# A change to a kernel

A Trainium2 kernel in Tile for eight cores. Each change is traced through the code before it is run; then its result is given, and at the end why.

## The inputs

From the reference program:

~~~python
kernel_name = 'mk_adj_ffn_d2_adj_256_c34b57'
~~~

The reference program's inputs, by name, type and shape, before any split over the cores:

~~~text
x: bfloat16 [3327, 256]
adj: bfloat16 [3327, 3327]
L0_gnn_W: bfloat16 [256, 256]
L0_ffn_Wg: bfloat16 [8, 256]
L0_ffn_bg: bfloat16 [8]
L0_ffn_W1: bfloat16 [8, 1024, 256]
L0_ffn_b1: bfloat16 [8, 1024]
L0_ffn_W2: bfloat16 [8, 256, 1024]
L0_ffn_b2: bfloat16 [8, 256]
L1_gnn_W: bfloat16 [256, 256]
L1_gnn_b: bfloat16 [256]
L1_ffn_ln_w: bfloat16 [256]
L1_ffn_ln_b: bfloat16 [256]
L1_ffn_W: bfloat16 [256, 256]
L1_ffn_b: bfloat16 [256]
~~~

## The kernel

This version passes the check below.

~~~python
import concourse.bass as bass
import concourse.tile as tile
from concourse import mybir
from concourse.masks import make_identity
ACT = mybir.ActivationFunctionType
ALU = mybir.AluOpType
AX = mybir.AxisListType
BF = mybir.dt.bfloat16
HF = mybir.dt.float16
F32 = mybir.dt.float32
I32 = mybir.dt.int32
N = 3327
NP = 3328
PAD = 3224
L = 416
T = 832
Q = 104
KT = 26
EPS = 1e-5
RG = [list(range(8))]
MAGIC = 1594964096.0
K1 = -2.253598286535116
K0 = 2.2827170399537615
def input_shard_spec():
    c = ("core_a", "core_b", "hbm")
    return {"L0_ffn_W1": (c, None, None), "L0_ffn_W2": (c, None, None)}
def kernel(tc, ins, outs):
    nc = tc.nc
    V, S_, G_, PE = nc.vector, nc.scalar, nc.gpsimd, nc.tensor
    out = outs[0]
    pid = nc.partition_id()
    off = pid * Q
    off3 = nc.s_assert_within(off + 3 * T - (pid + 1) // 8, 0, N - Q, skip_runtime_bounds_check_because="pid < 8")
    def mm(o, l, r, start, stop):
        PE.matmul(o, l, r, start=start, stop=stop, skip_group_check=True)
    def allgather(dst, src, pattern, **sizes):
        with tc.collective(replica_groups=RG, shared_outs=[dst], sems=1) as cc:
            inc = cc.remote_dma_broadcast_einops(
                dst, src, remote_sem=cc.sems[0], repeat=pattern, sizes=sizes or None)
            cc.wait_inc(cc.sems[0], inc, acquire=[dst])
    def rsqrt(pool, o, x, shape, name):
        y = pool.tile(shape, F32, name=name + "y")
        z = pool.tile(shape, F32, name=name + "z")
        V.tensor_scalar(y[:].bitcast(I32), x.bitcast(I32), -0.5, MAGIC, ALU.mult, ALU.add)
        V.tensor_tensor(z[:], y[:], y[:], ALU.mult)
        V.tensor_tensor(z[:], z[:], x, ALU.mult)
        V.scalar_tensor_tensor(z[:], z[:], K1, z[:], ALU.add, ALU.mult)
        V.scalar_tensor_tensor(o, z[:], K0, y[:], ALU.add, ALU.mult)
    with tc.sbuf_pool(name="const", bufs=1) as C:
        ib = C.tile([128, 128], BF, name="ib")
        make_identity(nc, ib[:])
        ih = C.tile([128, 128], HF, name="ih")
        V.tensor_copy(ih[:], ib[:])
        i01 = C.tile([128, 128], HF, name="i01")
        V.tensor_scalar(i01[:], ib[:], 0.01, None, ALU.mult)
        if32 = C.tile([128, 128], F32, name="if32")
        V.tensor_copy(if32[:], ib[:])
        oneb = C.tile([1, 128], BF, name="oneb")
        V.memset(oneb[:], 1.0)
        xl = C.tile([Q, 4, 256], BF, name="xl")
        x = ins["x"]
        AP_ = tc.sbuf_pool(name="apool", bufs=1)
        A_pool = AP_.__enter__()
        A = A_pool.tile([Q, 4, NP], BF, name="A")
        adj = ins["adj"]
        for t in range(4):
            o = off + t * T if t < 3 else off3
            nc.sync.dma_start(out=A[:, t, 0:PAD], in_=adj[bass.ds(o, Q), 0:PAD])
            nc.sync.dma_start(out=A[:, t, PAD + 1:NP], in_=adj[bass.ds(o, Q), PAD:N])
            V.memset(A[:, t, PAD:PAD + 1], 0.0)
            S_.dma_start(out=xl[:, t, :], in_=x[bass.ds(o, Q), :])
        WP_ = tc.sbuf_pool(name="wraw", bufs=1)
        WP = WP_.__enter__()
        w1s = WP.tile([128, 8, 256], BF, name="w1s")
        w2s = WP.tile([128, 2, 1024], BF, name="w2s")
        S_.dma_start(out=w1s[:], in_=ins["L0_ffn_W1"][0].rearrange("(b p) d -> p b d", p=128))
        S_.dma_start(out=w2s[:], in_=ins["L0_ffn_W2"][0].rearrange("(b p) d -> p b d", p=128))
        wsm = {}
        for nm in ("L0_gnn_W", "L1_gnn_W", "L1_ffn_W"):
            wsm[nm] = WP.tile([128, 2, 256], BF, name=nm + "s")
            G_.dma_start(out=wsm[nm][:], in_=ins[nm].rearrange("(b p) d -> p b d", p=128))
        wg = WP.tile([8, 256], BF, name="wg")
        G_.dma_start(out=wg[:], in_=ins["L0_ffn_Wg"][:, :])
        bg = C.tile([1, 8], BF, name="bg")
        G_.dma_start(out=bg[:], in_=ins["L0_ffn_bg"][None, :])
        b1s = WP.tile([64, 128], BF, name="b1s")
        G_.dma_start(out=b1s[:], in_=ins["L0_ffn_b1"].rearrange("e (b p) -> (e b) p", p=128))
        b2 = C.tile([8, 256], BF, name="b2")
        G_.dma_start(out=b2[:], in_=ins["L0_ffn_b2"][:, :])
        vec = WP.tile([128, 2, 2], BF, name="vec")
        G_.dma_start(out=vec[:, 0, :], in_=ins["L1_gnn_b"].rearrange("(h p) -> p h", p=128))
        G_.dma_start(out=vec[:, 1, :], in_=ins["L1_ffn_ln_b"].rearrange("(h p) -> p h", p=128))
        fb = C.tile([1, 256], BF, name="fb")
        G_.dma_start(out=fb[:], in_=ins["L1_ffn_b"][None, :])
        lnw = WP.tile([128, 256], BF, name="lnw")
        G_.dma_start(out=lnw[:], in_=ins["L1_ffn_ln_w"][None, :].broadcast_to([128, 256]))
        mrow = WP.tile([1, NP], F32, name="mrow")
        G_.memset(mrow[:], 1.0)
        G_.memset(mrow[:, PAD:PAD + 1], 0.0)
        mdram = nc.dram_tensor("mask_dram", [NP], F32)
        G_.dma_start(out=mdram[None, :], in_=mrow[:])
        mask = C.tile([Q, 4], F32, name="mask")
        nc.sync.dma_start(out=mask[:], in_=mdram[:].rearrange("(t c) -> t c", t=4)[:, bass.ds(off, Q)].rearrange("t q -> q t"))
        WA = C.tile([128, 8, 4096], BF, name="WA")
        wown = WP.tile([128, 4096], BF, name="wown")
        w0T = C.tile([128, 2, 256], BF, name="w0T")
        w1gT = C.tile([128, 2, 256], BF, name="w1gT")
        wfT = WP.tile([128, 2, 256], BF, name="wfT")
        wpT = C.tile([128, 2, 256], HF, name="wpT")
        wgT = C.tile([128, 2, 8], BF, name="wgT")
        b1 = C.tile([128, 64], F32, name="b1")
        cB = C.tile([128, 256], F32, name="cB")
        bcol = C.tile([128, 2], F32, name="bcol")
        V.tensor_copy(bcol[:], vec[:, 0, :])
        AT = C.tile([128, KT, L], BF, name="AT")
        G = C.tile([128, KT, 258], HF, name="G")
        with tc.psum_pool(name="psT", bufs=3) as PT, tc.psum_pool(name="psM", bufs=1) as PM:
            for i in range(4):
                pt = PT.tile([128, 8, 128], BF, name="pt", tag="pt")
                for j in range(8):
                    b = (i % 2) * 8 + j
                    if i < 2:
                        PE.transpose(pt[:, j, :], w1s[:, j, i * 128:(i + 1) * 128], ib[:])
                    else:
                        PE.transpose(pt[:, j, :], w2s[:, b % 2, (b // 2) * 128:(b // 2 + 1) * 128], ib[:])
                (V.tensor_copy if i % 2 else S_.copy)(
                    wown[:, i * 1024:(i + 1) * 1024], pt[:].rearrange("p a b -> p (a b)"))
            allgather(WA[:], wown[:], "R p f -> S p R f")
            deg = C.tile([Q, 4], F32, name="deg")
            junk = WP.tile([Q, NP], BF, name="junk")
            for t in range(4):
                av = A[:, t, :].rearrange("q (p k) -> q k p", k=KT)
                for g, (k0, k1) in enumerate(((0, 9), (9, 18), (18, 26))):
                    pt = PT.tile([128, 9, Q], BF, name="pa", tag="pt")
                    for k in range(k0, k1):
                        PE.transpose(pt[:, k - k0, :], av[:, k], ib[:Q, :Q])
                    eng = V.tensor_copy if (g + t) % 2 else S_.copy
                    eng(AT[:, k0:k1, t * Q:(t + 1) * Q], pt[:, :k1 - k0, :])
                if t % 2:
                    V.tensor_reduce(deg[:, t:t + 1], A[:, t, :], AX.X, ALU.add)
                else:
                    S_.activation(junk[:], A[:, t, :], ACT.Copy, accum_out=deg[:, t:t + 1])
            def tr4(dst, src, idt, dt):
                pt = PT.tile([128, 2, 2, 128], dt, name="pw", tag="pt")
                for kh in range(2):
                    for ob in range(2):
                        PE.transpose(pt[:, kh, ob, :], src[:, ob, kh * 128:(kh + 1) * 128], idt)
                V.tensor_copy(dst[:].rearrange("p k f -> p (k f)"), pt[:].rearrange("p a b c -> p (a b c)"))
            tr4(w0T, wsm["L0_gnn_W"], ib[:], BF)
            tr4(w1gT, wsm["L1_gnn_W"], ib[:], BF)
            tr4(wfT, wsm["L1_ffn_W"], ib[:], BF)
            wps = WP.tile([128, 2, 256], F32, name="wps")
            wph = WP.tile([128, 2, 256], HF, name="wph")
            rm = WP.tile([128, 2], F32, name="rm")
            for h in range(2):
                V.tensor_tensor(wps[:, h, :], wsm["L1_ffn_W"][:, h, :], lnw[:], ALU.mult)
            V.tensor_reduce(rm[:], wps[:], AX.X, ALU.add)
            V.tensor_scalar(rm[:], rm[:], 1.0 / 256, None, ALU.mult)
            for h in range(2):
                V.tensor_scalar(wph[:, h, :], wps[:, h, :], rm[:, h:h + 1], None, ALU.subtract)
            tr4(wpT, wph, ih[:], HF)
            pt = PT.tile([128, 2, 32], BF, name="pg", tag="pt")
            for kh in range(2):
                PE.transpose(pt[:, kh, 0:8], wg[:, kh * 128:(kh + 1) * 128], ib[:8, :8])
            V.tensor_copy(wgT[:], pt[:, :, 0:8])
            pt = PT.tile([128, 64], BF, name="pb", tag="pt")
            PE.transpose(pt[:], b1s[:], ib[:64, :64])
            V.tensor_copy(b1[:], pt[:])
            pc = PM.tile([128, 256], F32, name="pc", tag="pc")
            for kh in range(2):
                mm(pc[:], vec[:, 1, kh:kh + 1].broadcast_to([128, 128]), wfT[:, kh, :], kh == 0, False)
            mm(pc[:], oneb[:, :], fb[:, :], False, True)
            V.tensor_copy(cB[:], pc[:])
            dinv = C.tile([Q, 4], F32, name="dinv")
            V.tensor_scalar(deg[:], deg[:], 1.0, None, ALU.add)
            rsqrt(C, dinv[:], deg[:], [Q, 4], "dg")
            mv = C.tile([Q, 4, 2], F32, name="mv")
            st = C.tile([Q, 4, 6], F32, name="st")
            rs = C.tile([Q, 4], F32, name="rs")
            ve = C.tile([Q, 4], F32, name="ve")
            def ln_stats(src):
                for t in range(4):
                    V.bn_stats(st[:, t, :], src[:, t, :])
                    V.bn_aggr(mv[:, t, :], st[:, t, :])
                V.tensor_scalar(ve[:], mv[:, :, 1], EPS, None, ALU.add)
                rsqrt(C, rs[:], ve[:], [Q, 4], "ln")
            Sl = C.tile([Q, 4, 258], HF, name="Sl")
            ln_stats(xl)
            rd = C.tile([Q, 4], F32, name="rd")
            V.tensor_tensor(rd[:], rs[:], dinv[:], ALU.mult)
            for t in range(4):
                V.tensor_scalar(Sl[:, t, 0:256], xl[:, t, :], mv[:, t, 0:1], rd[:, t:t + 1], ALU.subtract, ALU.mult)
            V.tensor_copy(Sl[:, :, 256], dinv[:])
            V.tensor_copy(Sl[:, :, 257], dinv[:])
            def share(width):
                with tc.collective(replica_groups=RG, shared_outs=[G[:]], sems=1) as cc:
                    inc = 0
                    for t in range(4):
                        inc += cc.remote_dma_broadcast_einops(
                            G[32 * t:32 * t + 32, :, 0:width], Sl[:, t, 0:width], remote_sem=cc.sems[0],
                            repeat="R (a b) f -> S (R a) b f", sizes=dict(a=4))
                    cc.wait_inc(cc.sems[0], inc, acquire=[G[:]])
            share(258)
        WP_.__exit__(None, None, None)
        AP_.__exit__(None, None, None)
        x1 = C.tile([Q, 4, 256], F32, name="x1")
        yt = C.tile([128, 2, 440], HF, name="yt")
        V.memset(yt[:, :, 416:440], 0.0)
        def aggregate(PS):
            ys = [PS.tile([128, L], F32, name=f"y{h}", tag=f"y{h}") for h in range(2)]
            for h in range(2):
                hs = slice(h * 128, h * 128 + 128)
                for k in range(KT):
                    mm(ys[h][:], G[:, k, hs], AT[:, k, :], k == 0, False)
                for t in range(4):
                    mm(ys[h][:, t * Q:(t + 1) * Q], Sl[:, t, hs], ih[:Q, :Q], False, t == 3)
            V.tensor_copy(yt[:, 0, 0:L], ys[0][:])
            S_.copy(yt[:, 1, 0:L], ys[1][:])
        srow = C.tile([1, 440], HF, name="srow")
        V.memset(srow[:], 0.0)
        lT = C.tile([128, 2, 440], HF, name="lT")
        V.memset(lT[:, :, 416:440], 0.0)
        comb = C.tile([Q, 4, 8], F32, name="comb")
        lh = C.tile([Q, 4, 256], HF, name="lh")
        with tc.psum_pool(name="psA", bufs=1) as PS, tc.psum_pool(name="psB", bufs=2) as PB, \
                tc.sbuf_pool(name="tmpA", bufs=2) as TP:
            aggregate(PS)
            for t in range(4):
                p = PB.tile([128, 256], F32, name="p", tag="p")
                for kh in range(2):
                    mm(p[:], yt[:, kh, t * Q:t * Q + 128], w0T[:, kh, :], kh == 0, kh == 1)
                r = TP.tile([Q, 256], F32, name="r")
                S_.activation(r[:], p[:Q, :], ACT.Relu, scale=dinv[:, t:t + 1])
                V.tensor_tensor(x1[:, t, :], r[:], xl[:, t, :], ALU.add)
            ps = PS.tile([1, L], F32, name="ps")
            for k in range(KT):
                mm(ps[:], G[:, k, 256:257], AT[:, k, :], k == 0, False)
            for t in range(4):
                mm(ps[:, t * Q:(t + 1) * Q], Sl[:, t, 256:257], ih[:Q, :Q], False, t == 3)
            V.tensor_copy(srow[:, 0:L], ps[:])
            def transpose_rows(src, dst):
                for t in range(4):
                    pt = PB.tile([128, 2, Q], HF, name="ptr", tag="p")
                    for kh in range(2):
                        PE.transpose(pt[:, kh, :], src[:, t, kh * 128:(kh + 1) * 128], ih[:Q, :Q])
                    V.tensor_copy(dst[:, :, t * Q:(t + 1) * Q], pt[:])
            ln_stats(x1)
            for t in range(4):
                V.tensor_scalar(lh[:, t, :], x1[:, t, :], mv[:, t, 0:1], rs[:, t:t + 1], ALU.subtract, ALU.mult)
            transpose_rows(lh, lT)
            gs = C.tile([Q, 4, 8], F32, name="gs")
            for t in range(4):
                p = PB.tile([128, 256], F32, name="pg2", tag="p")
                for kh in range(2):
                    mm(p[:, 0:8], lT[:, kh, t * Q:t * Q + 128], wgT[:, kh, :], kh == 0, False)
                mm(p[:, 0:8], oneb[:, :], bg[:, :], False, True)
                V.tensor_copy(gs[:, t, :], p[:Q, 0:8])
            m8 = C.tile([Q, 4, 8], F32, name="m8")
            for t in range(4):
                V.max(m8[:, t, :], gs[:, t, :])
            df = C.tile([Q, 4], F32, name="df")
            V.tensor_tensor(df[:], m8[:, :, 1], m8[:, :, 0], ALU.subtract)
            th = C.tile([Q, 4], F32, name="th")
            S_.activation(th[:], df[:], ACT.Tanh, scale=0.5)
            g1 = C.tile([Q, 4], F32, name="g1")
            g2 = C.tile([Q, 4], F32, name="g2")
            V.tensor_scalar(g2[:], th[:], 0.5, 0.5, ALU.mult, ALU.add)
            V.tensor_scalar(g1[:], th[:], -0.5, 0.5, ALU.mult, ALU.add)
            c2 = C.tile([Q, 4, 8], F32, name="c2")
            for t in range(4):
                V.tensor_scalar(comb[:, t, :], gs[:, t, :], m8[:, t, 0:1], g1[:, t:t + 1], ALU.is_equal, ALU.mult)
                V.tensor_scalar(c2[:, t, :], gs[:, t, :], m8[:, t, 1:2], g2[:, t:t + 1], ALU.is_equal, ALU.mult)
            V.tensor_tensor(comb[:], comb[:], c2[:], ALU.add)
            ch = C.tile([Q, 4, 8], HF, name="ch")
            V.tensor_copy(ch[:], comb[:])
            chT = C.tile([8, 440], HF, name="chT")
            V.memset(chT[:], 0.0)
            pt = PB.tile([128, 4, Q], HF, name="pct", tag="p")
            for t in range(4):
                PE.transpose(pt[:8, t, :], ch[:, t, :], ih[:Q, :Q])
            V.tensor_copy(chT[:, 0:L], pt[:8].rearrange("p t q -> p (t q)"))
            for t in range(4):
                p = PB.tile([128, 256], F32, name="pb2", tag="p")
                mm(p[:], chT[:, t * Q:t * Q + 128], b2[:, :], True, True)
                V.tensor_tensor(x1[:, t, :], p[:Q, :], x1[:, t, :], ALU.add)
        hbuf = [C.tile([128, 440], HF, name=f"hb{i}") for i in range(4)]
        for hbt in hbuf:
            V.memset(hbt[:, 416:440], 0.0)
        with tc.psum_pool(name="psH", bufs=3) as PH, tc.psum_pool(name="psY", bufs=2) as PY:
            for e in range(8):
                y = [PY.tile([128, 2, 256], F32, name=f"ye{i}", tag=f"ye{i}") for i in range(2)]
                for hb in range(8):
                    ph = PH.tile([128, L], F32, name="ph", tag="ph")
                    for kh in range(2):
                        c0 = kh * 1024 + hb * 128
                        mm(ph[:], WA[:, e, c0:c0 + 128], lT[:, kh, 0:L], kh == 0, kh == 1)
                    hcur = hbuf[hb % 4]
                    bc = b1[:, e * 8 + hb:e * 8 + hb + 1]
                    if hb % 2:
                        V.tensor_scalar(hcur[:, 0:L], ph[:], bc, 0.0, ALU.add, ALU.max)
                    else:
                        S_.activation(hcur[:, 0:L], ph[:], ACT.Relu, bias=bc)
                    w2 = WA[:, e, 2048 + hb * 256:2048 + (hb + 1) * 256]
                    for t in range(4):
                        mm(y[t // 2][:, t % 2, :], hcur[:, t * Q:t * Q + 128], w2,
                           hb == 0 and t % 2 == 0, hb == 7)
                for t in range(4):
                    V.scalar_tensor_tensor(x1[:, t, :], y[t // 2][:Q, t % 2, :], comb[:, t, e:e + 1],
                                           x1[:, t, :], ALU.mult, ALU.add)
        istdB = C.tile([128, 256], F32, name="istdB")
        qrow = C.tile([1, 256], HF, name="qrow")
        wS = C.tile([128, 2, 256], HF, name="wS")
        with tc.psum_pool(name="psA2", bufs=1) as PS, tc.psum_pool(name="psB2", bufs=2) as PB:
            ln_stats(x1)
            V.tensor_tensor(rs[:], rs[:], mask[:], ALU.mult)
            dg = C.tile([Q, 4], F32, name="dg1")
            V.tensor_scalar(dg[:], deg[:], 0.0, None, ALU.is_gt)
            V.tensor_tensor(dinv[:], dinv[:], dg[:], ALU.mult)
            V.tensor_tensor(rd[:], rs[:], dinv[:], ALU.mult)
            for t in range(4):
                V.tensor_scalar(Sl[:, t, 0:256], x1[:, t, :], mv[:, t, 0:1], rd[:, t:t + 1], ALU.subtract, ALU.mult)
            share(256)
            for t in range(4):
                V.tensor_scalar(lh[:, t, :], x1[:, t, :], mv[:, t, 0:1], rs[:, t:t + 1], ALU.subtract, ALU.mult)
            for t in range(4):
                pt = PB.tile([128, 2, Q], HF, name="ptr2", tag="p")
                for kh in range(2):
                    PE.transpose(pt[:, kh, :], lh[:, t, kh * 128:(kh + 1) * 128], ih[:Q, :Q])
                V.tensor_copy(lT[:, :, t * Q:(t + 1) * Q], pt[:])
            zst = C.tile([128, 2, 6], F32, name="zst")
            zmv = C.tile([128, 2, 2], F32, name="zmv")
            for h in range(2):
                zt = PS.tile([128, L], F32, name=f"zt{h}", tag=f"zt{h}")
                for kh in range(2):
                    mm(zt[:], w1gT[:, kh, h * 128:(h + 1) * 128], lT[:, kh, 0:L], kh == 0, kh == 1)
                V.bn_stats(zst[:, h, :], zt[:])
                V.bn_aggr(zmv[:, h, :], zst[:, h, :])
            zall = C.tile([128, 8, 4], F32, name="zall")
            allgather(zall[:], zmv[:].rearrange("p a b -> p (a b)"), "R p f -> S p R f")
            zv = zall[:].rearrange("p r (h s) -> p h s r", s=2)
            e2 = C.tile([128, 2, 8], F32, name="e2")
            sm = C.tile([128, 2], F32, name="sm")
            sq = C.tile([128, 2], F32, name="sq")
            vr = C.tile([128, 2], F32, name="vr")
            V.tensor_tensor(e2[:], zv[:, :, 0, :], zv[:, :, 0, :], ALU.mult)
            V.tensor_tensor(e2[:], e2[:], zv[:, :, 1, :], ALU.add)
            V.tensor_reduce(sm[:], zv[:, :, 0, :], AX.X, ALU.add)
            V.tensor_reduce(sq[:], e2[:], AX.X, ALU.add)
            V.tensor_scalar(sm[:], sm[:], float(L) / N, None, ALU.mult)
            V.tensor_tensor(vr[:], sm[:], sm[:], ALU.mult)
            V.tensor_scalar(vr[:], vr[:], -float(N) / (N - 1), None, ALU.mult)
            V.scalar_tensor_tensor(vr[:], sq[:], float(L) / (N - 1), vr[:], ALU.mult, ALU.add)
            V.tensor_scalar(vr[:], vr[:], 0.0, None, ALU.max)
            istd = C.tile([128, 2], F32, name="istd")
            rsqrt(C, istd[:], vr[:], [128, 2], "zs")
            V.tensor_tensor(istd[:], istd[:], vr[:], ALU.mult)
            V.tensor_scalar(istd[:], istd[:], 1e-6, None, ALU.add)
            V.reciprocal(istd[:], istd[:])
            V.tensor_tensor(sm[:], sm[:], bcol[:], ALU.add)
            V.tensor_tensor(sm[:], bcol[:], sm[:], ALU.subtract)
            V.tensor_tensor(sm[:], sm[:], istd[:], ALU.mult)
            pi = PS.tile([128, 256], F32, name="pi")
            pq = PS.tile([128, 256], F32, name="pq")
            for h in range(2):
                mm(pi[:, h * 128:(h + 1) * 128], istd[:, h:h + 1].broadcast_to([128, 128]), if32[:], True, True)
                mm(pq[:, h * 128:(h + 1) * 128], sm[:, h:h + 1].broadcast_to([128, 128]), if32[:], True, True)
            V.tensor_copy(istdB[:], pi[:])
            V.tensor_copy(qrow[:], pq[0:1, :])
            for kh in range(2):
                V.tensor_tensor(wS[:, kh, :], w1gT[:, kh, :], istdB[:], ALU.mult)
            aggregate(PS)
            for t in range(4):
                p = PB.tile([128, 256], F32, name="p3", tag="p")
                for kh in range(2):
                    mm(p[:], yt[:, kh, t * Q:t * Q + 128], wS[:, kh, :], kh == 0, False)
                mm(p[:], srow[:, t * Q:t * Q + 128], qrow[:], False, True)
                V.scalar_tensor_tensor(x1[:, t, :], p[:Q, :], dinv[:, t:t + 1], x1[:, t, :], ALU.mult, ALU.add)
        with tc.psum_pool(name="psF", bufs=1) as PF, tc.sbuf_pool(name="ffn", bufs=1) as FP:
            ln_stats(x1)
            vt = [FP.tile([Q, 256], HF, name=f"v{c}") for c in range(4)]
            tt = [FP.tile([Q, 256], HF, name=f"t{c}") for c in range(4)]
            mt = [FP.tile([128, 2, 130], HF, name=f"m{c}") for c in range(4)]
            b1k = [PF.tile([128, 512], F32, name=f"bk{c}") for c in range(4)]
            uk = [PF.tile([128, 512], F32, name=f"uk{c}") for c in range(4)]
            jk = [FP.tile([Q, 128], F32, name=f"jk{c}") for c in range(4)]
            xc = FP.tile([Q, 4, 256], F32, name="xc")
            ob = FP.tile([Q, 4, 256], BF, name="ob")
            og = [FP.tile([Q, 8, 256], BF, name=f"og{c}") for c in range(4)]
            idn = FP.tile([Q, Q], F32, name="idn")
            V.tensor_scalar(idn[:], if32[:Q, :Q], 1.0 / 256, None, ALU.mult)
            sc = [[FP.tile([Q, 1], F32, name=f"s{c}_{i}") for i in range(6)] for c in range(4)]
            for c in range(4):
                V.memset(mt[c][:], 0.0)
                V.memset(mt[c][:, :, 128:130], 1.0 / 256)
                V.tensor_scalar(vt[c][:], x1[:, c, :], mv[:, c, 0:1], rs[:, c:c + 1], ALU.subtract, ALU.mult)
                V.tensor_tensor(xc[:, c, :], x1[:, c, :], cB[:Q, :], ALU.add)
            for it in range(30):
                for c in range(4):
                    v, t_, m, bk, u = vt[c], tt[c], mt[c], b1k[c], uk[c]
                    na, nx, y, z, q, r = sc[c]
                    S_.activation(t_[:], v[:], ACT.Tanh)
                    for h in range(2):
                        mm(bk[:, h * Q:(h + 1) * Q], v[:, h * 128:(h + 1) * 128], ih[:Q, :Q], h == 0, False)
                    for h in range(2):
                        mm(bk[:, h * Q:(h + 1) * Q], t_[:, h * 128:(h + 1) * 128], i01[:Q, :Q], False, h == 1)
                    S_.activation(m[:, :, 0:Q], bk[:, 0:2 * Q].rearrange("p (h q) -> p h q", h=2), ACT.Silu)
                    for h in range(2):
                        mm(bk[:, 208:337], m[:, h, 0:128], m[:, h, 0:129], h == 0, h == 1)
                    for h in range(2):
                        mm(u[:, 0:256], m[:, h, 0:128], wpT[:, h, :], h == 0, h == 1)
                    V.tensor_scalar(na[:], bk[:Q, 336:337], bk[:Q, 336:337], -EPS, ALU.mult, ALU.add)
                    V.tensor_scalar(na[:], na[:], -1.0, None, ALU.mult)
                    V.tensor_tensor_reduce(jk[c][:, :Q], bk[:Q, 208:208 + Q], idn[:], 1.0, na[:], ALU.mult, ALU.add, nx[:])
                    V.tensor_scalar(y[:].bitcast(I32), nx[:].bitcast(I32), -0.5, MAGIC, ALU.mult, ALU.add)
                    V.scalar_tensor_tensor(z[:], y[:], nx[:], y[:], ALU.mult, ALU.mult)
                    V.scalar_tensor_tensor(q[:], z[:], K1, z[:], ALU.add, ALU.mult)
                    V.scalar_tensor_tensor(r[:], q[:], K0, y[:], ALU.add, ALU.mult)
                    if it < 29:
                        V.scalar_tensor_tensor(v[:], u[:Q, 0:256], r[:], cB[:Q, :], ALU.mult, ALU.add)
                    else:
                        V.scalar_tensor_tensor(ob[:, c, :], u[:Q, 0:256], r[:], xc[:, c, :], ALU.mult, ALU.add)
            for c in range(4):
                allgather(og[c][:], ob[:, c, :], "R q f -> S q R f")
                if c < 3:
                    nc.sync.dma_start(
                        out=out[c * T:(c + 1) * T, :].rearrange("(R q) d -> q R d", q=Q), in_=og[c][:])
                else:
                    nc.sync.dma_start(
                        out=out[c * T:PAD, :].rearrange("(R q) d -> q R d", q=Q), in_=og[c][:, 0:7, :])
                    nc.sync.dma_start(out=out[PAD:N, :], in_=og[c][1:Q, 7, :])
~~~

## The check

Each version is built for the chip and then run in the instruction-level simulator with its race detector on. The run must end, and the outputs must be finite and agree with the reference within bounds. A version can fail by a data race, a semaphore race, a deadlock, NaN or inf, wrong values, a read of memory that it has not written, or a refusal by the build. The simulator fills memory that was never written with NaN and refuses most reads of bytes that still belong to an earlier tile. Tile gives a tile its slot at its first write; tiles of one tag take their slots in the order in which the code first writes them, while other ready work may be reordered; a deadlock over slots is found when the kernel is built.

## Change 1, to the kernel above

~~~diff
--- before.py
+++ after.py
@@ -106,7 +106,7 @@
         w0T = C.tile([128, 2, 256], BF, name="w0T")
         w1gT = C.tile([128, 2, 256], BF, name="w1gT")
         wfT = WP.tile([128, 2, 256], BF, name="wfT")
-        wpT = C.tile([128, 2, 256], HF, name="wpT")
+        wpT = C.tile([128, 2, 258], HF, name="wpT")
         wgT = C.tile([128, 2, 8], BF, name="wgT")
         b1 = C.tile([128, 64], F32, name="b1")
         cB = C.tile([128, 256], F32, name="cB")
@@ -145,10 +145,10 @@
                 for kh in range(2):
                     for ob in range(2):
                         PE.transpose(pt[:, kh, ob, :], src[:, ob, kh * 128:(kh + 1) * 128], idt)
-                V.tensor_copy(dst[:].rearrange("p k f -> p (k f)"), pt[:].rearrange("p a b c -> p (a b c)"))
-            tr4(w0T, wsm["L0_gnn_W"], ib[:], BF)
-            tr4(w1gT, wsm["L1_gnn_W"], ib[:], BF)
-            tr4(wfT, wsm["L1_ffn_W"], ib[:], BF)
+                V.tensor_copy(dst, pt[:].rearrange("p a b c -> p a (b c)"))
+            tr4(w0T[:], wsm["L0_gnn_W"], ib[:], BF)
+            tr4(w1gT[:], wsm["L1_gnn_W"], ib[:], BF)
+            tr4(wfT[:], wsm["L1_ffn_W"], ib[:], BF)
             wps = WP.tile([128, 2, 256], F32, name="wps")
             wph = WP.tile([128, 2, 256], HF, name="wph")
             rm = WP.tile([128, 2], F32, name="rm")
@@ -158,7 +158,8 @@
             V.tensor_scalar(rm[:], rm[:], 1.0 / 256, None, ALU.mult)
             for h in range(2):
                 V.tensor_scalar(wph[:, h, :], wps[:, h, :], rm[:, h:h + 1], None, ALU.subtract)
-            tr4(wpT, wph, ih[:], HF)
+            V.memset(wpT[:, :, 256:258], 1.0 / 256)
+            tr4(wpT[:, :, 0:256], wph, ih[:], HF)
             pt = PT.tile([128, 2, 32], BF, name="pg", tag="pt")
             for kh in range(2):
                 PE.transpose(pt[:, kh, 0:8], wg[:, kh * 128:(kh + 1) * 128], ib[:8, :8])
@@ -377,48 +378,114 @@
                 V.scalar_tensor_tensor(x1[:, t, :], p[:Q, :], dinv[:, t:t + 1], x1[:, t, :], ALU.mult, ALU.add)
         with tc.psum_pool(name="psF", bufs=1) as PF, tc.sbuf_pool(name="ffn", bufs=1) as FP:
             ln_stats(x1)
-            vt = [FP.tile([Q, 256], HF, name=f"v{c}") for c in range(4)]
-            tt = [FP.tile([Q, 256], HF, name=f"t{c}") for c in range(4)]
-            mt = [FP.tile([128, 2, 130], HF, name=f"m{c}") for c in range(4)]
-            b1k = [PF.tile([128, 512], F32, name=f"bk{c}") for c in range(4)]
-            uk = [PF.tile([128, 512], F32, name=f"uk{c}") for c in range(4)]
-            jk = [FP.tile([Q, 128], F32, name=f"jk{c}") for c in range(4)]
+            us = [FP.tile([128, 256], HF, name=f"us{c}") for c in range(4)]
+            v0 = [FP.tile([Q, 256], HF, name=f"v0{c}") for c in range(4)]
+            dg = [FP.tile([128, Q], HF, name=f"dg{c}") for c in range(4)]
+            tt = [FP.tile([128, 2, Q], HF, name=f"t{c}") for c in range(4)]
+            mt = [FP.tile([128, 2, 128], HF, name=f"m{c}") for c in range(4)]
+            ms = [FP.tile([128, 2, 128], HF, name=f"ms{c}") for c in range(4)]
+            vk = [PF.tile([128, 512], F32, name=f"vk{c}") for c in range(4)]
+            uk = PF.tile([128, 4, 512], F32, name="uk")
             xc = FP.tile([Q, 4, 256], F32, name="xc")
             ob = FP.tile([Q, 4, 256], BF, name="ob")
             og = [FP.tile([Q, 8, 256], BF, name=f"og{c}") for c in range(4)]
-            idn = FP.tile([Q, Q], F32, name="idn")
-            V.tensor_scalar(idn[:], if32[:Q, :Q], 1.0 / 256, None, ALU.mult)
-            sc = [[FP.tile([Q, 1], F32, name=f"s{c}_{i}") for i in range(6)] for c in range(4)]
+            m1 = FP.tile([128, 1], HF, name="mone")
+            V.memset(m1[:], 1.0 / 256)
+            sc = [[FP.tile([Q, 2], F32, name=f"s{g}_{i}") for i in range(6)] for g in range(2)]
             for c in range(4):
                 V.memset(mt[c][:], 0.0)
-                V.memset(mt[c][:, :, 128:130], 1.0 / 256)
-                V.tensor_scalar(vt[c][:], x1[:, c, :], mv[:, c, 0:1], rs[:, c:c + 1], ALU.subtract, ALU.mult)
+                V.memset(ms[c][:], 0.0)
+                V.memset(dg[c][96:128, :], 1.0)
+                V.tensor_copy(us[c][96:128, :], cB[96:128, :])
+                V.tensor_scalar(v0[c][:], x1[:, c, :], mv[:, c, 0:1], rs[:, c:c + 1], ALU.subtract, ALU.mult)
                 V.tensor_tensor(xc[:, c, :], x1[:, c, :], cB[:Q, :], ALU.add)
+            ops = []
+            def op(eng, dur, deps, fn):
+                ops.append((eng, dur, deps, fn))
+                return len(ops) - 1
+            def vt_mm(it, c):
+                for h in range(2):
+                    hs = slice(h * 128, h * 128 + 128)
+                    o = vk[c][:, h * Q:(h + 1) * Q]
+                    if it == 0:
+                        mm(o, v0[c][:, hs], ih[:Q, :Q], h == 0, False)
+                    else:
+                        mm(o, us[c][0:105, hs], dg[c][0:105, :], h == 0, False)
+            def u_mm(c):
+                for h in range(2):
+                    mm(uk[:, c, 0:257], mt[c][:, h, :], wpT[:, h, 0:257], h == 0, h == 1)
+            def e_mm(c):
+                for h in range(2):
+                    mm(uk[:, c, 257:258], ms[c][:, h, :], m1[:], h == 0, h == 1)
+            last = {}
             for it in range(30):
-                for c in range(4):
-                    v, t_, m, bk, u = vt[c], tt[c], mt[c], b1k[c], uk[c]
-                    na, nx, y, z, q, r = sc[c]
-                    S_.activation(t_[:], v[:], ACT.Tanh)
-                    for h in range(2):
-                        mm(bk[:, h * Q:(h + 1) * Q], v[:, h * 128:(h + 1) * 128], ih[:Q, :Q], h == 0, False)
-                    for h in range(2):
-                        mm(bk[:, h * Q:(h + 1) * Q], t_[:, h * 128:(h + 1) * 128], i01[:Q, :Q], False, h == 1)
-                    S_.activation(m[:, :, 0:Q], bk[:, 0:2 * Q].rearrange("p (h q) -> p h q", h=2), ACT.Silu)
-                    for h in range(2):
-                        mm(bk[:, 208:337], m[:, h, 0:128], m[:, h, 0:129], h == 0, h == 1)
-                    for h in range(2):
-                        mm(u[:, 0:256], m[:, h, 0:128], wpT[:, h, :], h == 0, h == 1)
-                    V.tensor_scalar(na[:], bk[:Q, 336:337], bk[:Q, 336:337], -EPS, ALU.mult, ALU.add)
-                    V.tensor_scalar(na[:], na[:], -1.0, None, ALU.mult)
-                    V.tensor_tensor_reduce(jk[c][:, :Q], bk[:Q, 208:208 + Q], idn[:], 1.0, na[:], ALU.mult, ALU.add, nx[:])
-                    V.tensor_scalar(y[:].bitcast(I32), nx[:].bitcast(I32), -0.5, MAGIC, ALU.mult, ALU.add)
-                    V.scalar_tensor_tensor(z[:], y[:], nx[:], y[:], ALU.mult, ALU.mult)
-                    V.scalar_tensor_tensor(q[:], z[:], K1, z[:], ALU.add, ALU.mult)
-                    V.scalar_tensor_tensor(r[:], q[:], K0, y[:], ALU.add, ALU.mult)
+                for g in range(2):
+                    a, x_, y, z, q, r = sc[g]
+                    cs = (2 * g, 2 * g + 1)
+                    E2, MU = uk[:Q, 2 * g:2 * g + 2, 257], uk[:Q, 2 * g:2 * g + 2, 256]
+                    d = {}
+                    for c in cs:
+                        k = last.get(c, [])
+                        v = op("P", .12, k, lambda it=it, c=c: vt_mm(it, c))
+                        t = op("A", .225, [v], lambda c=c: S_.activation(
+                            tt[c][:].rearrange("p h q -> p (h q)"), vk[c][:, 0:2 * Q], ACT.Tanh))
+                        i = op("P", .12, [t], lambda c=c: mm(
+                            vk[c][:, 0:2 * Q], i01[:], tt[c][:].rearrange("p h q -> p (h q)"), False, True))
+                        d[c, "s"] = op("A", .225, [i], lambda c=c: S_.activation(
+                            mt[c][:, :, 0:Q], vk[c][:, 0:2 * Q].rearrange("p (h q) -> p h q", h=2), ACT.Silu))
+                        d[c, "m"] = op("V", .17, [d[c, "s"]], lambda c=c: V.tensor_tensor(
+                            ms[c][:, :, 0:Q], mt[c][:, :, 0:Q], mt[c][:, :, 0:Q], ALU.mult))
+                        d[c, "u"] = op("P", .27, [d[c, "s"]], lambda c=c: u_mm(c))
+                        d[c, "e"] = op("P", .08, [d[c, "m"]], lambda c=c: e_mm(c))
+                    qa = op("A", .06, [d[c, "u"] for c in cs], lambda a=a, MU=MU: S_.square(a[:], MU))
                     if it < 29:
-                        V.scalar_tensor_tensor(v[:], u[:Q, 0:256], r[:], cB[:Q, :], ALU.mult, ALU.add)
-                    else:
-                        V.scalar_tensor_tensor(ob[:, c, :], u[:Q, 0:256], r[:], xc[:, c, :], ALU.mult, ALU.add)
+                        e0 = op("A", .27, [d[cs[0], "u"]], lambda c=cs[0]: S_.copy(us[c][0:Q, :], uk[:Q, c, 0:256]))
+                        e1 = op("V", .33, [d[cs[1], "u"]], lambda c=cs[1]: V.tensor_copy(us[c][0:Q, :], uk[:Q, c, 0:256]))
+                        ev = (e0, e1)
+                    o = op("V", .07, [qa] + [d[c, "e"] for c in cs], lambda a=a, x_=x_, E2=E2: V.scalar_tensor_tensor(
+                        x_[:], E2, EPS, a[:], ALU.add, ALU.subtract))
+                    o = op("V", .07, [o], lambda x_=x_, y=y: V.tensor_scalar(
+                        y[:].bitcast(I32), x_[:].bitcast(I32), -0.5, MAGIC, ALU.mult, ALU.add))
+                    o = op("V", .07, [o], lambda y=y, z=z: V.tensor_tensor(z[:], y[:], y[:], ALU.mult))
+                    o = op("V", .07, [o], lambda x_=x_, z=z: V.tensor_tensor(z[:], z[:], x_[:], ALU.mult))
+                    o = op("V", .07, [o], lambda q=q, z=z: V.scalar_tensor_tensor(q[:], z[:], K1, z[:], ALU.add, ALU.mult))
+                    o = op("V", .07, [o], lambda q=q, y=y, r=r: V.scalar_tensor_tensor(r[:], q[:], K0, y[:], ALU.add, ALU.mult))
+                    for j, c in enumerate(cs):
+                        if it < 29:
+                            n = op("V", .15, [o], lambda c=c, j=j, r=r: V.tensor_scalar(
+                                dg[c][0:Q, :], ih[:Q, :Q], r[:, j:j + 1], None, ALU.mult))
+                            last[c] = [n, ev[j]]
+                        else:
+                            op("V", .36, [o], lambda c=c, j=j, r=r: V.scalar_tensor_tensor(
+                                ob[:, c, :], uk[:Q, c, 0:256], r[:, j:j + 1], xc[:, c, :], ALU.mult, ALU.add))
+            n = len(ops)
+            succ = [[] for _ in range(n)]
+            for i, (_, _, deps, _) in enumerate(ops):
+                for p in deps:
+                    succ[p].append(i)
+            lat = lambda p, i: 0.06 if ops[p][0] == ops[i][0] == "V" else (0.0 if ops[p][0] == ops[i][0] else 0.12)
+            rem = [0.0] * n
+            for i in range(n - 1, -1, -1):
+                rem[i] = ops[i][1] + max([lat(i, s) + rem[s] for s in succ[i]], default=0.0)
+            ndep = [len(o[2]) for o in ops]
+            ready = [0.0] * n
+            pend = [i for i in range(n) if not ndep[i]]
+            free = {"P": 0.0, "A": 0.0, "V": 0.0}
+            order = []
+            while pend:
+                i = min(pend, key=lambda i: (max(ready[i], free[ops[i][0]]), -rem[i]))
+                pend.remove(i)
+                t0 = max(ready[i], free[ops[i][0]])
+                free[ops[i][0]] = t0 + ops[i][1]
+                order.append(i)
+                for s in succ[i]:
+                    ready[s] = max(ready[s], t0 + ops[i][1] + lat(i, s))
+                    ndep[s] -= 1
+                    if not ndep[s]:
+                        pend.append(s)
+            with tc.manual_schedule():
+                for i in order:
+                    ops[i][3]()
             for c in range(4):
                 allgather(og[c][:], ob[:, c, :], "R q f -> S q R f")
                 if c < 3:
~~~

### Trace

**Step 1. The hunks.**
- `wpT` grows from `[128, 2, 256]` to `[128, 2, 258]`, fp16, pool `C`.
- `tr4` now takes a destination access pattern and copies `"p a b c -> p a (b c)"` into it. Three callers pass `w0T[:]`, `w1gT[:]` and `wfT[:]`.
- `V.memset(wpT[:, :, 256:258], 1.0 / 256)` is new, and `tr4` for `wpT` targets columns 0:256.
- The FFN section drops `vt, jk, idn, b1k` and the old `uk`. It adds `us, v0, dg, ms, vk, m1`, a single `uk` of `[128, 4, 512]`, and `[Q, 2]` scratch per group of two chunks.
- Instructions become lambdas in `ops`. A greedy list schedule forms `order`, and they are emitted under `tc.manual_schedule()`.

**Step 2. Does `tr4` still match shapes?** `pt` is `[128, 2, 2, 128]`, and the grouped view is `[128, 2, 256]`. `w0T[:]` and `wpT[:, :, 0:256]` are also `[128, 2, 256]`. Columns 256:258 come from the memset, so `wpT[:, h, 0:257]` is fully written. The old whole-tile reader `wpT[:, h, :]` is removed. Growth here is 8 bytes per partition. This closes.

**Step 3. Space.** PSUM: four `vk` tiles of 2 KiB take four banks, and `uk` takes 4 × 2 KiB, four more. The sum is 16 KiB, exactly the eight banks, with `psA2` and `psB2` already closed. SBUF in `ffn`: the dropped tiles give back about 9.3 KiB and the new ones take about 11 KiB, at a time when `A` and `WP` have been released (about 70 KiB). It fits.

**Step 4. Is the first trip's matmul well formed?** At `it == 0`, `vt_mm` uses `v0[c][:, hs]` as `[104, 128]` and `ih[:Q, :Q]`, giving `[128, 104]`, the transpose of v. For h = 0 `start` is True, for h = 1 False. The Trainium skill's PSUM page says the start clears the bits of the whole bank on the written quadrants, so columns 104:208 overwrite. The `i01` matmul then adds 0.01·tanh over 0:208, where bits are set. All outputs span 128 partitions, so quadrants agree. The sum is v + 0.01·tanh(v), transposed, as before.

**Step 5. Are rows 0:105 of `us` and `dg` written before `it == 1`?** `V.memset(dg[c][96:128, :], 1.0)` and `V.tensor_copy(us[c][96:128, :], cB[96:128, :])` set row 104; both start at partition 96 with 32 rows. Rows 0:104 of `us` come from `e0` or `e1`, and of `dg` from `ih * r`, both in `last[c]`. Rows 96:104 are first filler, then overwritten, in program order. Row 104 stays `cB` against ones. `cB` comes from broadcast stationaries, so every row is the same bias. The product is r[q]·u[q, f] + cB[f], the old update.

**Step 6. Does `e_mm` destroy `u_mm`'s result in the same bank?** `e_mm` writes column 257 with `start` on h = 0, clearing the bank's bits. Each of `u_mm` and `e_mm` is one op holding both halves, so neither group is open during the other. Only bits are cleared, not data. Either order leaves columns 0:257 and 257 intact.

**Step 7. Is the variance the same?** Old: diag/256 + EPS − mean². New: column 256 is Σm/256, `a` its square, column 257 is Σm²/256, and `x_` is E2 + EPS − a. `mt` columns 104:128 are zero from the memset, and only `[:Q]` is read. m² is rounded to fp16, an error near 2^-12 relative per term that averages over 256 features. `r` is rounded to fp16 in `dg`, and `us` likewise, about 5e-4 at most each; the old code rounded v to fp16 each trip. With silu values near one, no overflow appears. The bounds are not printed, so a small numeric risk remains.

**Step 8. Does the reordered emission break any write-after-read that `deps` omits?** An op enters `pend` only at `ndep == 0`, so `order` is topological. For a middle trip `it`, chunk c:
- `vk[c]` is rewritten by v(it+1), behind n(it), behind the rsqrt chain, behind e, m and silu(it), the last reader.
- `mt` and `ms` are rewritten behind v(it+1), so after u(it) and e(it).
- `uk[c]` is rewritten by u(it+1). Its readers are `qa` and the E2 op, both ahead of n(it), and the evacuation `ev[j]`, which is in `last[c]`.
- `dg[c]` and `us[c]` are rewritten after v(it+1) has been emitted, through its chain.
- `a, x_, y, z, q, r` are shared by two chunks. `qa(it+1)` needs both chunks' u(it+1), hence both n(it), so both readers of `r` come first.
On trip 29 the final op reads `uk`, `r` and `xc` and nothing overwrites them. Every needed order is present in emission, and Tile derives the semaphores from it.

**Step 9. Bank conflicts.** ACT's `square` reads banks 2g and 2g+1 while VectorE's `e1` may read bank 2g+1, and ACT's `e0` may meet the E2 read; `deps` orders neither pair. The PSUM page warns that even two reads collide. Tile's bank tracker serializes any same-bank pair of two engines within a tensor, and `uk` is one tensor. Groups g = 0 and g = 1 use disjoint banks. What `manual_schedule` does inside is not printed; it appears to fix order only.

**Step 10. Operand legality.** `scalar_tensor_tensor` reads E2 from PSUM and `a` from SBUF, one PSUM input. `ms` multiplies two SBUF inputs from partition 0. The `square` operand `[Q, 2]` steps one bank, and the skill's advanced page allows reading several banks in one instruction. Matmul outputs of 257, 1, 104 and 208 columns each stay in one bank. `tt` is contiguous, so its flattened view holds.

**Step 11. Closures and cycles.** Each lambda binds `c`, `it`, `j` and scratch by default arguments, so late binding changes nothing. The new `dg` list shadows the tile `dg1`, whose last use came earlier. Every `ffn` tile has its own tag, so no slot waits on another, and per-engine order follows one global topological order, leaving no cycle.

**Step 12. Weighing.** No certain fault was found. The riskiest new access is the two-bank read of `uk` by `square` beside `e1`, closed by the tracker on the single `uk` tile; next is fp16 rounding of `r` and m². The forecast is a pass.

Verdict before the run: it passes the check (chance of passing: 83 in 100).

### Result

The version passed the check.

## Why change 1 passed

A near version deadlocked:

~~~text
concourse.bass_interp.DeadlockException: Deadlock detected!
Tile m1_1524 (needed by I-1562, InstMemset from kernel.py::396) is waiting for a slot of tag 'm1' (without tag= or offset=, a tile's tag is its name) of pool 'ffn' (bufs=1); all of that tag's slots are held by m1_1542.
If the tiles on a line above must be live at the same time, raise bufs= for their tag or give some of them another tag.
Core 0, ins I-1599, InstActivation from kernel.py::434 deadlocked waiting for instruction I-1562, InstMemset from kernel.py::396 to complete in instruction I-1599
[cut]
~~~

From that version to this one:

~~~diff
--- before.py
+++ after.py
@@ -390,5 +390,5 @@
             ob = FP.tile([Q, 4, 256], BF, name="ob")
             og = [FP.tile([Q, 8, 256], BF, name=f"og{c}") for c in range(4)]
-            m1 = FP.tile([128, 1], HF, name="m1")
+            m1 = FP.tile([128, 1], HF, name="mone")
             V.memset(m1[:], 1.0 / 256)
             sc = [[FP.tile([Q, 2], F32, name=f"s{g}_{i}") for i in range(6)] for g in range(2)]
~~~

The easiest place to break is a tag. A tile without `tag=` or `offset=` takes its name as its tag, and pool `ffn` has `bufs=1`. The list `mt = [FP.tile([128, 2, 128], HF, name=f"m{c}") for c in range(4)]` yields tags m0, m1, m2 and m3. The new constant column for `e_mm` must not use any of them. `m1 = FP.tile([128, 1], HF, name="mone")` gives it a tag of its own.

The near version had `name="m1"`, the tag of `mt[1]`. The two tiles then shared one slot. `V.memset(m1[:], 1.0 / 256)` comes before `V.memset(mt[c][:], 0.0)`, so the constant is written first and takes the slot. It must hold it until the last `e_mm`, while every `e_mm` of chunk 1 needs `mt[1]` first. The message fits: tile m1_1524 waits, for InstMemset I-1562, on a slot held by m1_1542; counted from the hunk above, line 396 is `V.memset(mt[c][:], 0.0)`, so m1_1524 is `mt[1]`. I-1599, an activation, waits on that memset. Tile found this while building, so no program existed.

In the passing version every `ffn` tile name is distinct, and the hand order keeps each producer ahead of its consumers.

The trace in hindsight. The forecast was right. Step 11 decided it: "Every `ffn` tile has its own tag, so no slot waits on another". That is true, but it is asserted without listing m0 to m3 against `mone`. Step 3's two figures hold once each tile is rounded up to 32 bytes per partition: `us`, `v0`, `dg`, `tt`, `mt`, `ms`, `mone` and `sc` come to 4 × (512 + 512 + 224 + 416 + 512 + 512) + 32 + 12 × 32 = 11168 bytes, about 10.9 KiB; the old `vt`, `tt`, `jk`, `mt`, `idn` and `sc` come to 4 × (512 + 512 + 512 + 544) + 416 + 24 × 32 = 9504 bytes, about 9.3 KiB, so growth is about 1.6 KiB and the fit stands. Step 9 leaves the inside of `manual_schedule` unseen, and step 7 the bounds. The result settles that both were acceptable to the checker, nothing about the chip.

To carry over. When a change adds a tile to a `bufs=1` pool, compare its name with every generated name such as `f"m{c}"`, since without `tag=` or `offset=` a tile's name is its tag, and two tiles of one tag that must be live at the same time deadlock the build when that tag has one slot.
